# A change to a kernel

A Trainium2 kernel in raw Bass. Each change is traced through the code before it is run; then its result is given, and at the end why.

## The inputs

From the reference program:

~~~python
kernel_name = 'mk_gnn_ffn_d1_gnn_r8_31bff4'
~~~

The reference program's inputs, by name, type and shape:

~~~text
x: float32 [6250, 256]
src: int32 [100000]
dst: int32 [100000]
edge_weight: float32 [100000]
L0_gnn_W: float32 [4, 256, 64]
L0_gnn_a_self: float32 [4, 64]
L0_gnn_a_neigh: float32 [4, 64]
L0_gnn_bias: float32 [4, 64]
L0_ffn_Wr: float32 [256, 8]
L0_ffn_br: float32 [8]
L0_ffn_W1: float32 [8, 256, 512]
L0_ffn_b1: float32 [8, 512]
L0_ffn_W2: float32 [8, 512, 256]
L0_ffn_b2: float32 [8, 256]
L0_ffn_gamma: float32 [256]
L0_ffn_beta: float32 [256]
~~~

## The kernel

This version passes the check below. Parts that the changes do not touch are left out, as marked.

~~~python
from contextlib import ExitStack, contextmanager
import concourse.bass as bass
from concourse import mybir
F32 = mybir.dt.float32
BF16 = mybir.dt.bfloat16
I32 = mybir.dt.int32
U32 = mybir.dt.uint32
ALU = mybir.AluOpType
ACT = mybir.ActivationFunctionType
AX_X = mybir.AxisListType.X
P = 128
N_NODES, D = 6250, 256
N_EDGES = 100000
HEADS, F_OUT = 4, 64
# ... lines 15 to 21 left out
TILES = -(-N_NODES // P)
PADDED = TILES * P
LAST = N_NODES - (TILES - 1) * P
ROWS = 32
BUCKETS = -(-N_NODES // ROWS)
DIGIT = 16
COLS = N_EDGES // P
# ... lines 29 to 43 stand in the diff
class Link:
    def __init__(self, eng, sem):
        self.eng, self.sem, self.count, self.reg, self.per = eng, sem, 0, None, 0
    def at(self):
        return self.count if self.reg is None else self.reg * self.per + self.count
    def mark(self, ins):
        ins.then_inc(self.sem, 1)
# ... lines 51 to 54 left out
    def __call__(self, ins):
        self.wait(self.mark(ins))
    def restart(self):
        self.wait(self.at())
# ... lines 59 to 61 left out
    def loop(self, reg, times, per):
        first = self.count
        self.reg, self.per = reg, per
        yield
        assert self.count - first == per, (self.count - first, per)
        self.reg, self.count = None, first + times * per
def gnn_ffn(nc, x, src, dst, edge_weight, W, a_self, a_neigh, bias, Wr, br, W1, b1, W2, b2, gamma, beta, out,
            table, self_scores, sorted_edges, bucket_list, gathered_nodes):
    with ExitStack() as ctx:
        def sb(name, shape, dt=F32):
            return ctx.enter_context(nc.sbuf_tensor(name, shape, dt))
        def sem(name):
            return ctx.enter_context(nc.semaphore(name))
        X = sb("X", [P, TILES, D])
        big = sb("big", [P, BUCKETS * (F_OUT + 1)])
        mid = sb("mid", [P, RING * GROUP * TABLE])
        low = sb("low", [P, 8192])
        slots = sb("slots", [P, CHUNKS, 4], I32)
# ... lines 80 to 88 left out
        onehot = mid[:, 0:RANK_GROUP * BUCKETS // 2].bitcast(BF16).rearrange("p (k b) -> p k b", b=BUCKETS)
        bucket_all = mid[:, 2048:3072].bitcast(I32)
        spread = mid[0:DIGIT, 3072:3584].rearrange("p (k b) -> p k b", k=2)
# ... lines 92 to 120 left out
        iota_b = sb("iota_b", [P, 256], BF16)
        chunk_i = sb("chunk_i", [P, 8], I32)
        chunk_f = sb("chunk_f", [P, 8])
        ident = sb("ident", [P, P])
        ident_b = sb("ident_b", [P, P], BF16)
# ... lines 126 to 131 stand in the diff
        masked = sb("masked", [P, 1])
        cnt = sb("cnt", [DIGIT, 6, DIGIT])
# ... lines 134 to 140 stand in the diff
        pos_i = sb("pos_i", [P, 3, RANK_GROUP], I32)
        staged = sb("staged", [P, 2, RANK_GROUP * 4], I32)
        bucket_row = sb("bucket_row", [1, 1024], I32)
        reset = sb("reset", [P, CHUNKS])
        bucket_f = reset[:, 0:COLS_PAD]
        w_prod = sb("w_prod", [P, D])
        w_ext = sb("w_ext", [P, 2, D + 2 * HEADS])
        stats = sb("stats", [P, TILES, 6])
        moments = sb("moments", [P, 6, TILES])
        ss_nodes = sb("ss_nodes", [P, TILES, HEADS])
        ss_rows = sb("ss_rows", [P, BUCKETS, HEADS])
        idx = sb("idx", [P, RING * GROUP], I32)
        in_bucket = sb("in_bucket", [P, 2, P], BF16)
        ss_blocks = sb("ss_blocks", [P, 2, 16])
# ... lines 155 to 161 stand in the diff
        wr = sb("wr", [P, 2, EXPERTS])
        rt = sb("rt", [P, 16, EXPERTS])
# ... lines 164 to 169 left out
        bank = [ctx.enter_context(nc.psum_tensor(f"bank{i}", [P, 512], F32)) for i in range(7)]
# ... lines 171 to 178 left out
        scattered = [sem("scattered_a"), sem("scattered_b")]
        slots_loaded = sem("slots_loaded")
        buckets_stored = sem("buckets_stored")
        buckets_loaded = sem("buckets_loaded")
        table_stored = [sem("table_stored_a"), sem("table_stored_b")]
        ss_stored = sem("ss_stored")
        ss_loaded = sem("ss_loaded")
        rows_gathered = [sem(f"rows_gathered_{j}") for j in range(RING)]
# ... lines 187 to 190 left out
        vec_step = sem("vec_step")
        act_step = sem("act_step")
        pool_step = sem("pool_step")
        rows_cleared = sem("rows_cleared")
# ... lines 195 to 200 stand in the diff
        hist_ready = sem("hist_ready")
        hist_masked = sem("hist_masked")
        hist_folded = sem("hist_folded")
        totals_ready = sem("totals_ready")
# ... lines 205 to 211 stand in the diff
        buckets_known = sem("buckets_known")
        ranks_ready = sem("ranks_ready")
        records_staged = sem("records_staged")
        w_ext_ready = sem("w_ext_ready")
# ... lines 216 to 219 left out
        xn_turned = sem("xn_turned")
        xnT_ready = sem("xnT_ready")
        feats_ready = sem("feats_ready")
        table_built = sem("table_built")
        edge_start = sem("edge_start")
        indices_staged = sem("indices_staged")
        mask_built = sem("mask_built")
        in_bucket_built = sem("in_bucket_built")
        in_bucket_turned = sem("in_bucket_turned")
        in_bucketT_copied = sem("in_bucketT_copied")
        ss_summed = sem("ss_summed")
        scores_built = sem("scores_built")
        scores_turned = sem("scores_turned")
        max_ready = sem("max_ready")
        probsT_ready = sem("probsT_ready")
        shrink_ready = sem("shrink_ready")
# ... lines 236 to 238 left out
        parts_added = sem("parts_added")
# ... lines 240 to 253 left out
        def buckets_of(eng, g):
            at = slice(g * GROUP, (g + 1) * GROUP) if isinstance(g, int) else bass.ds(g * GROUP, GROUP)
            return nc.values_load_multi_w_load_instructions(
                bucket_row[0:1, at], engines=[eng.engine], min_val=0, max_val=BUCKETS - 1,
                skip_runtime_bounds_check_because="it counts the buckets that start at the chunk or before, less one")[1]
        def there(g):
            return not isinstance(g, int) or 0 <= g < GROUPS
        block = ctx.enter_context(nc.Block())
        @block.sync
        def _(sp):
            head = COLS * P
            for dram, tile in ((src, row_i), (dst, col_i), (edge_weight, wgt)):
                sp.dma_start(tile[:, 0:COLS], dram[0:head].rearrange("(p c) -> p c", p=P)).then_inc(edges_loaded, 16)
# ... lines 267 to 272 left out
            sp.dma_start(X[:, 0:TILES - 1, :], x[0:full, :].rearrange("(t p) d -> p t d", p=P)).then_inc(x_loaded, 16)
            sp.dma_start(X[0:LAST, TILES - 1, :], x[full:N_NODES, :]).then_inc(x_loaded, 16)
# ... lines 275 to 277 left out
            for k, a in enumerate((a_self, a_neigh)):
                sp.dma_start(a_all[:, k, :], a.rearrange("h o -> (h o)").partition_broadcast(P)).then_inc(weights_loaded, 16)
            for h in range(HEADS):
                sp.dma_start(bias_all[h * ROWS:(h + 1) * ROWS, :],
                             bias[h, :].partition_broadcast(ROWS)).then_inc(weights_loaded, 16)
            sp.dma_start(wr[:, :, :], Wr.rearrange("(k p) e -> p k e", p=P)).then_inc(weights_loaded, 16)
# ... lines 284 to 294 stand in the diff
                    sp.dma_start(table[bass.ds(i * (2 * P) + b * P, P), :], table_rows[:, b, :]).then_inc(table_stored[b], 16)
            sp.wait_ge(table_built, TILES)
            sp.dma_start(table[(TILES - 1) * P:PADDED, :], table_rows[:, 0, :]).then_inc(table_stored[0], 16)
            sp.dma_start(self_scores.rearrange("(t p) h -> p t h", p=P), ss_nodes[:, :, :]).then_inc(ss_stored, 16)
            sp.wait_ge(ss_stored, 16)
# ... lines 300 to 307 stand in the diff
                sp.wait_ge(nodes_built, g + 1)
                for h in range(HEADS):
# ... lines 310 to 313 left out
            sp.wait_ge(nodes_stored[0], 16 * HEADS * 7)
            sp.wait_ge(nodes_stored[1], 16 * HEADS * 7)
# ... lines 316 to 338 left out
            sp.dma_start(out[(TILES - 1) * P:N_NODES, :], fin[0:LAST, 0, :]).then_inc(out_stored, 16)
            sp.wait_ge(out_stored, 16 * 13)
        @block.gpsimd
        def _(pool):
            step = Link(pool, pool_step)
            pool.memset(row_i[:, COLS:COLS_PAD], -1).then_inc(rows_cleared, 1)
            pool.iota(pid_i[:, :], pattern=[[0, 1]], base=0, channel_multiplier=1).then_inc(iota_ready, 1)
            pool.iota(col_id[:, :], pattern=[[1, 256]], base=0, channel_multiplier=0).then_inc(iota_ready, 1)
            pool.iota(chunk_i[:, :], pattern=[[1, 8]], base=0, channel_multiplier=8).then_inc(iota_ready, 1)
# ... lines 348 to 355 left out
            pool.dma_start(sorted_edges.rearrange("(p c) w -> p c w", p=P), slots[:, :, :]).then_inc(slots_cleared, 16)
            pool.memset(table_rows[:, :, :], 1.0).then_inc(pool_cleared, 1)
            pool.memset(ss_blocks[:, :, :], 0.0).then_inc(pool_cleared, 1)
            pool.wait_ge(slots_cleared, 16)
            def scatter(g, b, n=RANK_GROUP):
                step(pool.tensor_copy(staged[:, b, 0:4 * n].rearrange("p (c w) -> p c w", w=4),
                                      rec_i[:, bass.ds(g * RANK_GROUP, n) if not isinstance(g, int)
# ... lines 363 to 388 stand in the diff
            pool.wait_ge(table_stored[1], 16 * (TILES // 2))
            def gather(g, j):
                at = slice(g * GROUP, (g + 1) * GROUP) if isinstance(g, int) else bass.ds(g * GROUP, GROUP)
                step(pool.tensor_copy(idx[:, GROUP * j:GROUP * (j + 1)], slots[:, at, 1]))
                pool.sem_inc(indices_staged, 1)
                for c in range(GROUP * j, GROUP * (j + 1)):
                    pool.indirect_dma_start(rows_ring[:, c, :], None, table,
                                            bass.IndirectOffsetOnAxis(ap=idx[:, c:c + 1], axis=0)
                                            ).then_inc(rows_gathered[j], 16)
            for j in range(RING):
                gather(j, j)
            with pool.Fori(1, GROUPS // RING) as i, step.loop(i - 1, GROUPS // RING - 1, RING):
                for j in range(RING):
                    pool.wait_ge(parts_ready, RING * i + (j - RING + 1))
                    pool.wait_ge(rows_gathered[j], i * (16 * GROUP))
                    gather(RING * i + j, j)
        @block.tensor
        def _(pe):
            pe.wait_ge(digits_ready, 1)
            lot_hist = bank[0][:, 0:P]
            hi_lots = big[:, 0:COLS_PAD * 8].bitcast(BF16)
            lo_lots = big[:, COLS_PAD * 8:COLS_PAD * 16].bitcast(BF16)
# ... lines 411 to 413 left out
            with pe.Fori(1, COLS_PAD // LOT // 7) as i:
                for k in range(7):
                    mm = pe.matmul(lot_hist, hi_lots[:, bass.ds(i * (7 * P) + k * P, P)],
                                   lo_lots[:, bass.ds(i * (7 * P) + k * P, P)], start=False, stop=False,
                                   skip_group_check=True)
                mm.then_inc(hist_ready, 1)
            pe.wait_ge(hist_masked, 1)
            pe.matmul(bank[1][0:DIGIT, 0:P], same_digit[:, :], hist[:, :], start=True, stop=True).then_inc(hist_folded, 1)
            pe.wait_ge(totals_ready, 1)
            pe.matmul(bank[1][0:DIGIT, 128:129], before[0:DIGIT, 0:DIGIT], cnt[:, 3, DIGIT - 1:DIGIT],
                      start=True, stop=True).then_inc(prefix_ready, 1)
# ... lines 425 to 442 stand in the diff
                    mm = pe.transpose(bank[b][:, k * P:(k + 1) * P], xn[:, b, k * P:(k + 1) * P], ident[:, :])
                mm.then_inc(xn_turned, 1)
            def project(n, b):
                pe.wait_ge(xnT_ready, n + 1)
                if not isinstance(n, int) or n >= 2:
                    pe.wait_ge(table_built, n - 1)
                for k in range(2):
# ... lines 450 to 464 stand in the diff
                if not isinstance(g, int) or g >= 1:
                    pe.wait_ge(in_bucketT_copied, g)
# ... lines 467 to 480 left out
            def turn_probs(g, b):
                pe.wait_ge(probsT_ready, g + 1)
                if not isinstance(g, int) or g >= 2:
                    pe.wait_ge(probs_copied, g - 1)
                for c in range(GROUP):
                    mm = pe.transpose(bank[2 + b][:, c * P:(c + 1) * P], probsT[:, b, c * P:(c + 1) * P], ident[:, :])
                mm.then_inc(probs_turned, 1)
            def sum_parts(g, j, b):
                pe.wait_ge(probs_copied, g + 1)
                if not isinstance(g, int) or g >= 2:
                    pe.wait_ge(parts_added, g - 1)
                for c in range(GROUP):
                    for h in range(HEADS):
                        mm = pe.matmul(bank[4 + b][h * ROWS:(h + 1) * ROWS, c * (F_OUT + 1):(c + 1) * (F_OUT + 1)],
                                       probs[:, b, c * P + h * ROWS:c * P + (h + 1) * ROWS],
                                       rows_ring[:, GROUP * j + c, h * (F_OUT + 1):(h + 1) * (F_OUT + 1)],
                                       start=True, stop=True, tile_position=(0, h * ROWS))
                mm.then_inc(parts_ready, 1)
            def edge_step(s, j):
# ... lines 500 to 513 stand in the diff
                edge_step(s, s)
# ... lines 515 to 521 stand in the diff
                pe.wait_ge(xn_ready, n + (TILES + 1))
                if not first:
                    pe.wait_ge(xnT_ready, n + (TILES - 1))
# ... lines 525 to 529 left out
                mm.then_inc(xn_turned, 1)
# ... lines 531 to 538 left out
            def hidden_layer(s, b, n):
                for f in range(8):
# ... lines 541 to 543 left out
                    at = slice(s * 512, s * 512 + n) if isinstance(s, int) else bass.ds(s * 512, n)
# ... lines 545 to 571 left out
        def _(act):
# ... lines 573 to 585 left out
            act.wait_ge(pool_cleared, 2)
            act.wait_ge(ss_loaded, 16 * GROUP)
            act.wait_ge(buckets_loaded, 32)
            def copy_in_bucket(g, b):
                if not isinstance(g, int) or g >= 2:
                    act.wait_ge(ss_summed, g - 1)
                    act.wait_ge(scores_built, g - 1)
                for c, k in enumerate(buckets_of(act, g)):
                    act.copy(ss_blocks[c * ROWS:(c + 1) * ROWS, b, c * HEADS:(c + 1) * HEADS].unsqueeze(1),
                             ss_rows[c * ROWS:(c + 1) * ROWS, bass.ds(k, 1), :])
                act.wait_ge(in_bucket_turned, g + 1)
                act.copy(in_bucketT[:, b, :], turned_b).then_inc(in_bucketT_copied, 1)
                act.activation(mask[:, b, :], in_bucket[:, b, :], ACT.Identity, scale=-MASKED,
                               bias=masked[:, 0:1]).then_inc(mask_built, 1)
            def copy_probs(g, b):
# ... lines 601 to 603 left out
                act.copy(probs[:, b, :], bank[2 + b][:, :]).then_inc(probs_copied, 1)
            def exponentials(g, j):
                b = j % 2
                act.wait_ge(max_ready, g + 1)
                if not isinstance(g, int) or g >= 2:
                    act.wait_ge(probs_turned, g - 1)
                for c in range(GROUP):
# ... lines 611 to 625 stand in the diff
            for s in range(RING):
                edge_step(s, s)
            with act.Fori(1, GROUPS // RING - 1) as i:
# ... lines 629 to 634 left out
            def copy_hnT(n, b, at):
                act.wait_ge(xn_turned, n + (TILES + 1))
                act.copy(hnT[:, :, at], bank[b][:, 0:D].rearrange("p (k n) -> p k n", k=2)).then_inc(xnT_ready, 1)
# ... lines 638 to 641 left out
            for k in range(3):
                act.wait_ge(exp_in, k + 1)
                n = 2 if k == 2 else EXPERTS
                act.activation(rt[:, 2 + k, 0:n], rt[:, 5 + k, 0:n], ACT.Exp).then_inc(exp_out, 1)
# ... lines 646 to 668 left out
        def _(vec):
            step = Link(vec, vec_step)
            vec.memset(X[96:P, TILES - 1, :], 0.0).then_inc(nodes_cleared, 1)
            vec.memset(ones[:, :], 1.0).then_inc(consts_ready, 1)
            vec.memset(eps[:, :], LN_EPS).then_inc(consts_ready, 1)
            vec.memset(masked[:, :], MASKED).then_inc(masked_ready, 1)
            vec.wait_ge(iota_ready, 5)
            vec.tensor_copy(iota_f[:, :], col_id[:, :]).then_inc(consts_ready, 1)
            vec.tensor_copy(iota_b[:, :], col_id[:, :]).then_inc(consts_ready, 1)
# ... lines 678 to 694 stand in the diff
            def one_hots(dest):
                step(vec.tensor_copy(digit_f, digit_i))
                return vec.tensor_tensor(dest, digit_f.unsqueeze(2).broadcast_to([P, COLS_PAD, DIGIT]), iota_16,
# ... lines 698 to 713 left out
            vec.tensor_tensor(hist[:, :], bank[0][:, 0:P], same_lot[:, :], ALU.mult).then_inc(hist_masked, 1)
# ... lines 715 to 720 left out
            vec.tensor_tensor_scan(cnt[:, 3, :], ones[0:DIGIT, 0:DIGIT], cnt[:, 2, :], 0.0, ALU.mult,
                                   ALU.add).then_inc(totals_ready, 1)
# ... lines 723 to 727 left out
            step(vec.tensor_tensor(spread[:, 0, :].rearrange("k (h l) -> k h l", l=DIGIT),
                                   cnt[:, 4, :].unsqueeze(1).broadcast_to([DIGIT, DIGIT, DIGIT]),
                                   ident[0:DIGIT, 0:DIGIT].unsqueeze(2).broadcast_to([DIGIT, DIGIT, DIGIT]), ALU.mult))
            vec.tensor_scalar(spread[:, 1, :], spread[:, 0, :], float(P), None, ALU.mult).then_inc(spread_ready, 1)
            vec.wait_ge(base_ready, 1)
# ... lines 733 to 776 stand in the diff
                step(vec.tensor_tensor(m[:, 1, :], even[:, :, 1], odd[:, :, 1], ALU.subtract))
                step(vec.tensor_tensor(m[:, 2, :], even[:, :, 2], odd[:, :, 2], ALU.add))
                step(vec.tensor_tensor(m[:, 1, :], m[:, 1, :], m[:, 1, :], ALU.mult))
                step(vec.tensor_scalar(m[:, 1, :], m[:, 1, :], 0.25, None, ALU.mult))
                vec.scalar_tensor_tensor(m[:, 3, :], m[:, 2, :], 1.0 / D, m[:, 1, :], ALU.mult,
                                         ALU.add).then_inc(var_ready, 1)
# ... lines 783 to 786 left out
            with vec.Fori(0, 7) as i:
                for t in range(7):
                    at = bass.ds(i * 7 + t, 1)
# ... lines 790 to 794 left out
            def normalize(t, b):
                at = slice(t, t + 1) if isinstance(t, int) else bass.ds(t, 1)
                vec.tensor_scalar(xn[:, b:b + 1, :], X[:, at, :], moments[:, 4, at], moments[:, 5, at],
                                  ALU.mult, ALU.add).then_inc(xn_ready, 1)
            def build_table(n, b):
                vec.wait_ge(feats_ready, n + 1)
                vec.tensor_copy(table_rows[:, b, 0:SN].rearrange("p (h f) -> p h f", h=HEADS)[:, :, 0:F_OUT],
                                bank[3 + b][:, 0:D].rearrange("p (h f) -> p h f", h=HEADS))
                at = slice(n, n + 1) if isinstance(n, int) else bass.ds(n, 1)
# ... lines 804 to 823 stand in the diff
            step(vec.tensor_scalar(reset[:, 1:CHUNKS], reset[:, 1:CHUNKS], -FLOOR - LEAST, LEAST, ALU.mult, ALU.add))
            vec.memset(reset[:, 0:1], -FLOOR).then_inc(edge_start, 1)
# ... lines 826 to 832 stand in the diff
            def build_in_bucket(g, b):
                if not isinstance(g, int) or g >= 2:
                    vec.wait_ge(mask_built, g - 1)
# ... lines 836 to 842 stand in the diff
                    if not isinstance(g, int) or g >= 1:
                        vec.wait_ge(parts_added, g)
# ... lines 845 to 852 stand in the diff
                else:
                    part_settled[0] = step.mark(ins)
# ... lines 855 to 862 stand in the diff
                    vec.wait_ge(ss_summed, s + 1)
                    vec.wait_ge(rows_gathered[j], (turn + 1) * (16 * GROUP))
                    z, lrelu, e = (ez[:, b, n, :].rearrange("p (c h) -> p c h", h=HEADS) for n in range(3))
# ... lines 866 to 872 left out
                if there(s):
# ... lines 874 to 878 left out
                    vec.tensor_tensor(scores[:, b, :].rearrange("p (c h r) -> p c h r", c=GROUP, h=HEADS),
                                      mask[:, b, :].rearrange("p (c r) -> p c r", r=ROWS).unsqueeze(2)
                                      .broadcast_to(shape),
                                      e.unsqueeze(3).broadcast_to(shape), ALU.add).then_inc(scores_built, 1)
                if there(s - 1):
                    m = (j - 1) % RING
                    least, prev = mx[:, 1 - b, 0:4], mx[:, 1 - b, 4:8]
                    if m == 0:
                        step.mark(vec.tensor_copy(neg_max[:, 0:1], neg_max[:, RING * GROUP:RING * GROUP + 1]))
                    before_it = neg_max[:, GROUP * m:GROUP * (m + 1)]
                    now = neg_max[:, GROUP * m + 1:GROUP * (m + 1) + 1]
# ... lines 890 to 898 left out
                if there(s - 1):
                    step.wait(settled)
                    settled = step.mark(vec.tensor_tensor(prev, reset[:, chunks(s - 1)], before_it, ALU.max))
                if there(s + 2):
                    build_in_bucket(s + 2, b)
# ... lines 904 to 911 stand in the diff
            for s in range(RING):
                edge_step(s, s)
            step.restart()
# ... lines 915 to 927 stand in the diff
            step(vec.reciprocal(rden[:, :], rden[:, :]))
            for g in range(14):
                b = g % 2
                if g >= 2:
                    vec.wait_ge(nodes_stored[b], 16 * HEADS * (g // 2))
                at, shape = slice(14 * g, 14 * g + 14), [P, 14, F_OUT]
# ... lines 934 to 937 left out
            for g in range(7):
                b = g % 2
                vec.wait_ge(nodes_loaded[b], 16 * (g // 2 + 1))
                at = slice(7 * g, 7 * g + 7)
                vec.tensor_tensor(X[:, at, :], X[:, at, :], gnn_in[:, b, :, :], ALU.add).then_inc(nodes_added, 1)
# ... lines 943 to 949 left out
            with vec.Fori(0, (TILES - 1) // 2) as i:
                for b in range(2):
                    vec.wait_ge(xn_turned, 2 * i + (TILES + b))
# ... lines 953 to 980 left out
            def finish(s, tiles):
                if not isinstance(s, int) or s >= 1:
                    vec.wait_ge(out_stored, s * 16)
                for t in range(tiles):
                    q = s * 4 + t
                    at = slice(q, q + 1) if isinstance(q, int) else bass.ds(q, 1)
# ... lines 987 to 998 left out
                at = slice(s * 4, s * 4 + tiles) if isinstance(s, int) else bass.ds(s * 4, tiles)
# ... lines 1000 to 1009 left out
def kernel(**inputs):
# ... lines 1011 to 1016 left out
    for name in _INS:
        a = _np.ascontiguousarray(inputs[name])
        arrays[f"in_{name}_dram"] = a
        args.append(nc.dram_tensor(f"in_{name}_dram", a.shape, _mybir.dt.from_np(a.dtype), kind="ExternalInput").ap())
    args.append(nc.dram_tensor("out_0_dram", (N_NODES, D), F32, kind="ExternalOutput").ap())
    for name, shape, dt in (("table", (PADDED, TABLE), F32), ("self_scores", (PADDED, HEADS), F32),
                            ("sorted_edges", (P * CHUNKS, 4), I32), ("bucket_list", (1024,), I32),
                            ("gathered_nodes", (PADDED, D), F32)):
        args.append(nc.dram_tensor(name, shape, dt).ap())
# ... lines 1026 to 1028 left out
~~~

## The check

Each version is built for the chip and then run in the instruction-level simulator with its race detector on. The run must end, and the outputs must be finite and agree with the reference within bounds. A version can fail by a data race, a semaphore race, a deadlock, NaN or inf, wrong values, a read of memory that it has not written, or a refusal by the build. The simulator fills memory that was never written with NaN and refuses most reads of bytes that still belong to an earlier tile.

## Change 1, to the kernel above

~~~diff
--- before.py
+++ after.py
@@ -29,15 +29,16 @@
 TAIL = N_EDGES - COLS * P
 COLS_PAD = 784
 LOT = P // DIGIT
-RANK_GROUP = 11
-RANK_GROUPS = COLS // RANK_GROUP
+RANK_GROUP = 16
+RANK_PAIRS = COLS // (2 * RANK_GROUP)
+RANK_LAST = COLS - RANK_PAIRS * 2 * RANK_GROUP + 1
 GROUP = 4
 RING = 6
 GROUPS = 246
 CHUNKS = GROUP * GROUPS
 TABLE = HEADS * (F_OUT + 1) + HEADS
 SN = HEADS * (F_OUT + 1)
-assert COLS == RANK_GROUP * RANK_GROUPS and RANK_GROUPS % 2 == 1
+assert RANK_LAST <= RANK_GROUP and 2 * RANK_PAIRS == TILES - 1
 assert (N_EDGES + BUCKETS * (P - 1)) // P <= CHUNKS
 assert GROUPS % RING == 0 and RING % 2 == 0
 assert D == 2 * P and HEADS * ROWS == P and HEADS * F_OUT == D
@@ -126,6 +127,7 @@
         before = sb("before", [P, P])
         before_b = sb("before_b", [P, P], BF16)
         rest_b = sb("rest_b", [P, P], BF16)
+        ones_b = sb("ones_b", [P, P], BF16)
         ones = sb("ones", [P, 256])
         same_digit = sb("same_digit", [P, DIGIT])
         eps = sb("eps", [P, 1])
@@ -134,7 +136,7 @@
         cnt_i = sb("cnt_i", [DIGIT, 2, DIGIT], I32)
         base = sb("base", [P, BUCKETS])
         rden = base
-        scratch = sb("scratch", [P, BUCKETS])
+        scratch = sb("scratch", [P, 2, BUCKETS])
         bucket_of = sb("bucket_of", [P, 8])
         bucket_of_i = sb("bucket_of_i", [P, 8], I32)
         pos = sb("pos", [P, RANK_GROUP])
@@ -155,7 +157,7 @@
         ez = sb("ez", [P, 2, 3, 16])
         mx = sb("mx", [P, 2, 12])
         neg_max = sb("neg_max", [P, RING * GROUP + 1])
-        shrink = sb("shrink", [P, 2, GROUP])
+        shrink = sb("shrink", [P, 3, GROUP])
         bias_all = sb("bias_all", [P, F_OUT])
         mean_col = sb("mean_col", [P, 2])
         mean_all = sb("mean_all", [P, 2, P])
@@ -195,6 +197,7 @@
         nodes_cleared = sem("nodes_cleared")
         iota_ready = sem("iota_ready")
         pool_cleared = sem("pool_cleared")
+        sums_cleared = sem("sums_cleared")
         consts_ready = sem("consts_ready")
         masked_ready = sem("masked_ready")
         digits_ready = sem("digits_ready")
@@ -205,7 +208,6 @@
         prefix_ready = sem("prefix_ready")
         spread_ready = sem("spread_ready")
         base_ready = sem("base_ready")
-        base_copied = sem("base_copied")
         onehot_built = sem("onehot_built")
         ranks_summed = sem("ranks_summed")
         ranks_read = sem("ranks_read")
@@ -284,11 +286,6 @@
             sp.dma_start(rt[:, 0, :], br.partition_broadcast(P)).then_inc(weights_loaded, 16)
             sp.dma_start(gb_all[:, 0, :], gamma.partition_broadcast(P)).then_inc(weights_loaded, 16)
             sp.dma_start(gb_all[:, 1, :], beta.partition_broadcast(P)).then_inc(weights_loaded, 16)
-            sp.wait_ge(buckets_known, 1)
-            sp.dma_start(bucket_list.rearrange("(p j) -> p j", p=P), bucket_of_i[:, :]).then_inc(buckets_stored, 16)
-            sp.wait_ge(buckets_stored, 16)
-            sp.dma_start(bucket_row[:, :], bucket_list.rearrange("(a c) -> a c", a=1)).then_inc(buckets_loaded, 16)
-            sp.dma_start(bucket_all[:, :], bucket_list.partition_broadcast(P)).then_inc(buckets_loaded, 16)
             with sp.Fori(0, (TILES - 1) // 2) as i:
                 for b in range(2):
                     sp.wait_ge(table_built, 2 * i + b + 1)
@@ -300,8 +297,13 @@
             for c in range(GROUP):
                 sp.dma_start(ss_rows[c * ROWS:(c + 1) * ROWS, :, :],
                              self_scores.rearrange("(b r) h -> r b h", r=ROWS)).then_inc(ss_loaded, 16)
-            sp.wait_ge(scattered[0], 16 * (RANK_GROUP * (RANK_GROUPS + 1) // 2 + 1))
-            sp.wait_ge(scattered[1], 16 * (RANK_GROUP * (RANK_GROUPS - 1) // 2))
+            sp.wait_ge(buckets_known, 1)
+            sp.dma_start(bucket_list.rearrange("(p j) -> p j", p=P), bucket_of_i[:, :]).then_inc(buckets_stored, 16)
+            sp.wait_ge(buckets_stored, 16)
+            sp.dma_start(bucket_row[:, :], bucket_list.rearrange("(a c) -> a c", a=1)).then_inc(buckets_loaded, 16)
+            sp.dma_start(bucket_all[:, :], bucket_list.partition_broadcast(P)).then_inc(buckets_loaded, 16)
+            sp.wait_ge(scattered[0], 16 * (RANK_GROUP * RANK_PAIRS + RANK_LAST))
+            sp.wait_ge(scattered[1], 16 * RANK_GROUP * RANK_PAIRS)
             sp.dma_start(slots[:, :, :], sorted_edges.rearrange("(p c) w -> p c w", p=P)).then_inc(slots_loaded, 16)
             for g in range(14):
                 b = g % 2
@@ -363,26 +365,21 @@
                                             else slice(g * RANK_GROUP, g * RANK_GROUP + n), :]))
                 pool.sem_inc(records_staged, 1)
                 for k in range(n):
-                    rows = P if n == RANK_GROUP else TAIL
+                    rows = TAIL if n == RANK_LAST and k == n - 1 else P
                     pool.indirect_dma_start(
                         sorted_edges, bass.IndirectOffsetOnAxis(ap=staged[0:rows, b, 4 * k + 3:4 * k + 4], axis=0),
                         staged[0:rows, b, 4 * k:4 * k + 4], None).then_inc(scattered[b], 16)
             for g in range(2):
                 pool.wait_ge(ranks_ready, g + 1)
                 scatter(g, g)
-            with pool.Fori(1, RANK_GROUPS // 2) as i, step.loop(i - 1, RANK_GROUPS // 2 - 1, 2):
+            with pool.Fori(1, RANK_PAIRS) as i, step.loop(i - 1, RANK_PAIRS - 1, 2):
                 for b in range(2):
                     pool.wait_ge(ranks_ready, 2 * i + b + 1)
                     pool.wait_ge(scattered[b], i * (16 * RANK_GROUP))
                     scatter(2 * i + b, b)
-            half = RANK_GROUPS // 2
-            pool.wait_ge(ranks_ready, RANK_GROUPS)
-            pool.wait_ge(scattered[0], half * 16 * RANK_GROUP)
-            scatter(RANK_GROUPS - 1, 0)
-            pool.wait_ge(ranks_ready, RANK_GROUPS + 1)
-            pool.wait_ge(scattered[0], (half + 1) * 16 * RANK_GROUP)
-            scatter(RANK_GROUPS, 0, 1)
-            pool.memset(big[:, :], 0.0).then_inc(pool_cleared, 1)
+            pool.wait_ge(ranks_ready, 2 * RANK_PAIRS + 1)
+            pool.wait_ge(scattered[0], RANK_PAIRS * 16 * RANK_GROUP)
+            scatter(2 * RANK_PAIRS, 0, RANK_LAST)
             pool.wait_ge(slots_loaded, 16)
             pool.wait_ge(edge_start, 2)
             pool.wait_ge(table_stored[0], 16 * (TILES + 1) // 2)
@@ -425,18 +422,21 @@
             pe.wait_ge(spread_ready, 1)
             pe.matmul(bank[1][:, 256:256 + BUCKETS], ones[0:DIGIT, 0:P], spread[:, 0, 0:BUCKETS],
                       start=True, stop=True).then_inc(base_ready, 1)
-            running = bank[2][:, 0:BUCKETS]
-            pe.matmul(running, ones[0:DIGIT, 0:P], spread[:, 1, 0:BUCKETS], start=True, stop=False, skip_group_check=True)
+            running = [bank[2][:, 0:BUCKETS], bank[5][:, 0:BUCKETS]]
+            for r in running:
+                pe.matmul(r, ones[0:DIGIT, 0:P], spread[:, 1, 0:BUCKETS], start=True, stop=False, skip_group_check=True)
             def rank(n, k):
+                own = running[k % 2]
+                def add(weights, at):
+                    return pe.matmul(own, weights[:, :], onehot[:, at % RANK_GROUP, :], start=False, stop=False,
+                                     skip_group_check=True)
+                if not isinstance(n, int) or n >= 2:
+                    pe.wait_ge(ranks_read, n - 1)
+                    add(rest_b, k - 2)
                 pe.wait_ge(onehot_built, n + 1)
-                pe.matmul(running, before_b[:, :], onehot[:, k, :], start=False, stop=False,
-                          skip_group_check=True).then_inc(ranks_summed, 1)
-                pe.wait_ge(ranks_read, n + 1)
-                pe.matmul(running, rest_b[:, :], onehot[:, k, :], start=False, stop=False, skip_group_check=True)
-            with pe.Fori(0, RANK_GROUPS) as i:
-                for k in range(RANK_GROUP):
-                    rank(i * RANK_GROUP + k, k)
-            rank(COLS, 0)
+                if not isinstance(n, int) or n >= 1:
+                    add(ones_b, k - 1)
+                add(before_b, k).then_inc(ranks_summed, 1)
             def turn(n, b):
                 pe.wait_ge(xn_ready, n + 1)
                 for k in range(2):
@@ -450,15 +450,23 @@
                     mm = pe.matmul(bank[3 + b][:, 0:D + 2 * HEADS], xnT[:, b, k * P:(k + 1) * P], w_ext[:, k, :],
                                    start=(k == 0), stop=(k == 1))
                 mm.then_inc(feats_ready, 1)
+            for n in range(2 * RANK_GROUP):
+                rank(n, n % RANK_GROUP)
             pe.wait_ge(w_ext_ready, 1)
-            turn(0, 0)
             for n in range(2):
-                turn(n + 1, 1 - n)
+                turn(n, n)
                 project(n, n)
-            with pe.Fori(1, (TILES - 1) // 2) as i:
+            with pe.Fori(1, RANK_PAIRS) as i:
                 for b in range(2):
-                    turn(2 * i + b + 1, 1 - b)
-                    project(2 * i + b, b)
+                    for k in range(RANK_GROUP):
+                        rank(i * (2 * RANK_GROUP) + (b * RANK_GROUP + k), k)
+                        if k == 3:
+                            turn(2 * i + b, b)
+                        if k == 9:
+                            project(2 * i + b, b)
+            for k in range(RANK_LAST):
+                rank(2 * RANK_PAIRS * RANK_GROUP + k, k)
+            turn(TILES - 1, 0)
             project(TILES - 1, 0)
             def turn_in_bucket(g, b):
                 pe.wait_ge(in_bucket_built, g + 1)
@@ -500,14 +508,14 @@
                 b = j % 2
                 if there(s + 1):
                     turn_in_bucket(s + 1, 1 - b)
+                if there(s - 3):
+                    sum_parts(s - 3, (j - 3) % RING, 1 - b)
                 if there(s - 2):
-                    sum_parts(s - 2, (j - 2) % RING, b)
+                    turn_probs(s - 2, b)
                 if there(s):
                     turn_scores(s, b)
                 if there(s + 1):
                     sum_ss(s + 1, 1 - b)
-                if there(s - 1):
-                    turn_probs(s - 1, 1 - b)
             turn_in_bucket(0, 0)
             sum_ss(0, 0)
             for s in range(RING):
@@ -515,7 +523,7 @@
             with pe.Fori(1, GROUPS // RING - 1) as i:
                 for j in range(RING):
                     edge_step(RING * i + j, j)
-            for s in range(GROUPS - RING, GROUPS + 2):
+            for s in range(GROUPS - RING, GROUPS + 3):
                 edge_step(s, s % RING)
             mean_sum = bank[6][:, 0:2]
             def turn_tokens(n, b, rows, first=False):
@@ -611,15 +619,15 @@
                     e = act.activation(probsT[:, b, c * P:(c + 1) * P], bank[b][:, c * P:(c + 1) * P], ACT.Exp,
                                        bias=neg_max[:, GROUP * j + 1 + c:GROUP * j + 2 + c])
                 e.then_inc(probsT_ready, 1)
-                if not isinstance(g, int) or g >= 2:
-                    act.wait_ge(parts_added, g - 1)
-                act.activation(shrink[:, b, :], mx[:, b, 8:12], ACT.Exp).then_inc(shrink_ready, 1)
+                if not isinstance(g, int) or g >= 3:
+                    act.wait_ge(parts_added, g - 2)
+                act.activation(shrink[:, j % 3, :], mx[:, b, 8:12], ACT.Exp).then_inc(shrink_ready, 1)
             def edge_step(s, j):
                 b = j % 2
+                if there(s + 1):
+                    copy_in_bucket(s + 1, 1 - b)
                 if there(s - 2):
                     copy_probs(s - 2, b)
-                if there(s + 1):
-                    copy_in_bucket(s + 1, 1 - b)
                 if there(s - 1):
                     exponentials(s - 1, (j - 1) % RING)
             copy_in_bucket(0, 0)
@@ -678,17 +686,18 @@
             vec.tensor_copy(chunk_f[:, :], chunk_i[:, :]).then_inc(consts_ready, 1)
             vec.tensor_copy(ident_b[:, :], ident[:, :]).then_inc(consts_ready, 1)
             vec.tensor_copy(before_b[:, :], before[:, :]).then_inc(consts_ready, 1)
+            vec.memset(ones_b[:, :], 1.0).then_inc(consts_ready, 1)
             vec.tensor_scalar(rest_b[:, :], before[:, :], -1.0, 1.0, ALU.mult, ALU.add).then_inc(consts_ready, 1)
             vec.tensor_scalar(pid_d[:, 0:1], pid_i[:, :], 4, None, ALU.arith_shift_right).then_inc(consts_ready, 1)
             vec.tensor_scalar(pid_d[:, 1:2], pid_i[:, :], DIGIT - 1, None, ALU.bitwise_and).then_inc(consts_ready, 1)
             vec.tensor_scalar(col_hi[:, :], col_id[:, 0:P], 4, None, ALU.arith_shift_right).then_inc(consts_ready, 1)
-            vec.wait_ge(consts_ready, 11)
+            vec.wait_ge(consts_ready, 12)
             step(vec.tensor_copy(pid_f[:, :], pid_d[:, :]))
             step(vec.tensor_copy(col_hf[:, :], col_hi[:, :]))
             vec.tensor_scalar(same_lot[:, :], col_hf[:, :], pid_f[:, 0:1], None, ALU.is_equal).then_inc(consts_ready, 1)
             vec.tensor_scalar(same_digit[:, :], iota_f[:, 0:DIGIT], pid_f[:, 1:2], None,
                               ALU.is_equal).then_inc(consts_ready, 1)
-            vec.wait_ge(consts_ready, 13)
+            vec.wait_ge(consts_ready, 14)
             vec.wait_ge(edges_loaded, 48)
             vec.wait_ge(tail_loaded, 48)
             iota_16 = iota_f[:, 0:DIGIT].unsqueeze(1).broadcast_to([P, COLS_PAD, DIGIT])
@@ -733,44 +742,42 @@
             step(vec.tensor_copy(base[:, :], bank[1][:, 256:256 + BUCKETS]))
             def build_onehot(n, k):
                 at = slice(n, n + 1) if isinstance(n, int) else bass.ds(n, 1)
-                vec.tensor_scalar(onehot[:, k, :], iota_b[:, 0:BUCKETS], bucket_f[:, at], None,
+                vec.tensor_scalar(onehot[:, k % RANK_GROUP, :], iota_b[:, 0:BUCKETS], bucket_f[:, at], None,
                                   ALU.is_equal).then_inc(onehot_built, 1)
             def read_rank(n, k):
                 at = slice(n, n + 1) if isinstance(n, int) else bass.ds(n, 1)
+                if not isinstance(n, int) or n >= 2:
+                    vec.wait_ge(ranks_read, n - 1)
                 vec.wait_ge(ranks_summed, n + 1)
-                vec.scalar_tensor_tensor(scratch[:, :], iota_b[:, 0:BUCKETS], bucket_f[:, at], bank[2][:, 0:BUCKETS],
-                                         ALU.is_equal, ALU.mult, accum_out=pos[:, k:k + 1]).then_inc(ranks_read, 1)
+                vec.scalar_tensor_tensor(scratch[:, k % 2, :], iota_b[:, 0:BUCKETS], bucket_f[:, at],
+                                         bank[5 if k % 2 else 2][:, 0:BUCKETS], ALU.is_equal, ALU.mult,
+                                         accum_out=pos[:, k:k + 1]).then_inc(ranks_read, 1)
             def place(first, n):
+                vec.wait_ge(ranks_read, first + n)
                 step(vec.tensor_copy(pos_i[:, 0, 0:n], pos[:, 0:n]))
                 step(vec.tensor_scalar(pos_i[:, 1, 0:n], pos_i[:, 0, 0:n], P - 1, None, ALU.bitwise_and))
                 step(vec.tensor_scalar(pos_i[:, 2, 0:n], pos_i[:, 0, 0:n], 7, None, ALU.arith_shift_right))
                 at = slice(first, first + n) if isinstance(first, int) else bass.ds(first, n)
                 vec.scalar_tensor_tensor(rec_i[:, at, 3], pos_i[:, 1, 0:n], float(CHUNKS), pos_i[:, 2, 0:n],
                                          ALU.mult, ALU.add).then_inc(ranks_ready, 1)
-            build_onehot(0, 0)
-            with vec.Fori(0, RANK_GROUPS) as i, step.loop(i, RANK_GROUPS, 3):
+            for n in range(2):
+                build_onehot(n, n)
+            for g in range(2):
                 for k in range(RANK_GROUP):
-                    build_onehot(i * RANK_GROUP + (k + 1), (k + 1) % RANK_GROUP)
-                    if k:
-                        vec.wait_ge(ranks_read, i * RANK_GROUP + k)
-                    read_rank(i * RANK_GROUP + k, k)
-                vec.wait_ge(ranks_read, (i + 1) * RANK_GROUP)
-                place(i * RANK_GROUP, RANK_GROUP)
-            read_rank(COLS, 0)
-            vec.wait_ge(ranks_read, COLS + 1)
-            place(COLS, 1)
-            for j in range(8):
-                step(vec.scalar_tensor_tensor(scratch[:, :], base[:, :], chunk_f[:, j:j + 1], ones[:, 0:BUCKETS],
-                                              ALU.is_le, ALU.mult, accum_out=bucket_of[:, j:j + 1]))
-            vec.tensor_scalar(bucket_of_i[:, :], bucket_of[:, :], -1.0, None, ALU.add).then_inc(buckets_known, 1)
+                    build_onehot(g * RANK_GROUP + k + 2, k + 2)
+                    read_rank(g * RANK_GROUP + k, k)
+                place(g * RANK_GROUP, RANK_GROUP)
             vec.wait_ge(weights_loaded, 16 * 12)
             for k in range(2):
                 step(vec.tensor_copy(w_ext[:, k, 0:D], w_in[:, k, :]))
                 for at, a in ((D, 1), (D + HEADS, 0)):
                     step(vec.tensor_tensor(w_prod[:, :], w_in[:, k, :], a_all[:, a, :], ALU.mult))
-                    step(vec.tensor_reduce(w_ext[:, k, at:at + HEADS], w_prod[:, :].rearrange("p (h o) -> p h o", h=HEADS),
-                                           AX_X, ALU.add))
-            vec.memset(scratch[:, 0:1], 0.0).then_inc(w_ext_ready, 1)
+                    folded = vec.tensor_reduce(w_ext[:, k, at:at + HEADS],
+                                               w_prod[:, :].rearrange("p (h o) -> p h o", h=HEADS), AX_X, ALU.add)
+                    if k == 1 and a == 0:
+                        folded.then_inc(w_ext_ready, 1)
+                    else:
+                        step(folded)
             def layer_norm_terms(stats, m, which):
                 even, odd = stats[:, :, 0:3], stats[:, :, 3:6]
                 step(vec.tensor_tensor(m[:, 0, :], even[:, :, 1], odd[:, :, 1], ALU.add))
@@ -804,20 +811,36 @@
                 vec.tensor_copy(ss_nodes[:, at, :], bank[3 + b][:, D + HEADS:D + 2 * HEADS].unsqueeze(1))
                 vec.tensor_copy(table_rows[:, b, SN:TABLE], bank[3 + b][:, D:D + HEADS]).then_inc(table_built, 1)
             vec.wait_ge(pool_cleared, 1)
-            normalize(0, 0)
-            normalize(1, 1)
-            build_table(0, 0)
-            vec.wait_ge(xn_turned, 1)
-            normalize(2, 0)
-            build_table(1, 1)
-            with vec.Fori(1, (TILES - 1) // 2) as i:
+            for n in range(2):
+                normalize(n, n)
+            for n in range(2):
+                build_table(n, n)
+            with vec.Fori(1, RANK_PAIRS) as i, step.loop(i - 1, RANK_PAIRS - 1, 6):
                 for b in range(2):
-                    vec.wait_ge(xn_turned, 2 * i + b)
-                    normalize(2 * i + b + 1, 1 - b)
-                    vec.wait_ge(table_stored[b], i * 16)
-                    build_table(2 * i + b, b)
+                    for k in range(RANK_GROUP):
+                        n = i * (2 * RANK_GROUP) + (b * RANK_GROUP + k)
+                        build_onehot(n + 2, k + 2)
+                        read_rank(n, k)
+                        if k == 0:
+                            vec.wait_ge(xn_turned, 2 * i + (b - 1))
+                            normalize(2 * i + b, b)
+                        if k == 12:
+                            vec.wait_ge(table_stored[b], i * 16)
+                            build_table(2 * i + b, b)
+                    place(i * (2 * RANK_GROUP) + b * RANK_GROUP, RANK_GROUP)
+            for k in range(RANK_LAST):
+                if k + 2 < RANK_LAST:
+                    build_onehot(2 * RANK_PAIRS * RANK_GROUP + k + 2, k + 2)
+                read_rank(2 * RANK_PAIRS * RANK_GROUP + k, k)
+            place(2 * RANK_PAIRS * RANK_GROUP, RANK_LAST)
+            normalize(TILES - 1, 0)
             vec.wait_ge(table_stored[0], 16 * (TILES // 2))
             build_table(TILES - 1, 0)
+            vec.memset(big[:, :], 0.0).then_inc(sums_cleared, 1)
+            for j in range(8):
+                step(vec.scalar_tensor_tensor(scratch[:, 0, :], base[:, :], chunk_f[:, j:j + 1], ones[:, 0:BUCKETS],
+                                              ALU.is_le, ALU.mult, accum_out=bucket_of[:, j:j + 1]))
+            vec.tensor_scalar(bucket_of_i[:, :], bucket_of[:, :], -1.0, None, ALU.add).then_inc(buckets_known, 1)
             vec.wait_ge(buckets_loaded, 32)
             step(vec.tensor_tensor(reset[:, 1:CHUNKS], bucket_all[:, 1:CHUNKS], bucket_all[:, 0:CHUNKS - 1],
                                    ALU.not_equal))
@@ -826,7 +849,8 @@
             vec.memset(neg_max[:, RING * GROUP:RING * GROUP + 1], -FLOOR).then_inc(edge_start, 1)
             vec.wait_ge(edge_start, 2)
             vec.wait_ge(slots_loaded, 16)
-            vec.wait_ge(pool_cleared, 3)
+            vec.wait_ge(pool_cleared, 2)
+            vec.wait_ge(sums_cleared, 1)
             iota_rows = iota_f[:, 0:ROWS].unsqueeze(1).broadcast_to([P, GROUP, ROWS])
             def chunks(g):
                 return slice(g * GROUP, (g + 1) * GROUP) if isinstance(g, int) else bass.ds(g * GROUP, GROUP)
@@ -836,7 +860,7 @@
                 vec.tensor_tensor(in_bucket[:, b, :].rearrange("p (c r) -> p c r", r=ROWS),
                                   slots_f[:, chunks(g), 0:1].broadcast_to([P, GROUP, ROWS]), iota_rows,
                                   ALU.is_equal).then_inc(in_bucket_built, 1)
-            def add_part(g, b, c, k):
+            def add_part(g, j, c, k):
                 if c == 0:
                     vec.wait_ge(parts_ready, g + 1)
                     vec.wait_ge(shrink_ready, g + 1)
@@ -845,8 +869,8 @@
                 else:
                     step.wait(part_settled[0])
                 here = sums[:, bass.ds(k, 1), :]
-                ins = vec.scalar_tensor_tensor(here, here, shrink[:, b, c:c + 1],
-                                               bank[4 + b][:, c * (F_OUT + 1):(c + 1) * (F_OUT + 1)].unsqueeze(1),
+                ins = vec.scalar_tensor_tensor(here, here, shrink[:, j % 3, c:c + 1],
+                                               bank[4 + j % 2][:, c * (F_OUT + 1):(c + 1) * (F_OUT + 1)].unsqueeze(1),
                                                ALU.mult, ALU.add)
                 if c == GROUP - 1:
                     ins.then_inc(parts_added, 1)
@@ -855,8 +879,8 @@
             part_settled, coming = [0], []
             def edge_step(s, j):
                 b = j % 2
-                add = (lambda c: add_part(s - 3, 1 - b, c, k[c])) if there(s - 3) else (lambda c: None)
-                k = coming.pop() if there(s - 3) else None
+                add = (lambda c: add_part(s - 4, (j - 4) % RING, c, k[c])) if there(s - 4) else (lambda c: None)
+                k = coming.pop() if there(s - 4) else None
                 settled = None
                 if there(s):
                     turn = s // RING if isinstance(s, int) else i_now[0]
@@ -904,8 +928,8 @@
                 if there(s - 1):
                     step.wait(settled)
                     vec.tensor_tensor(mx[:, 1 - b, 8:12], now, prev, ALU.subtract).then_inc(max_ready, 1)
-                if there(s - 2):
-                    coming.append(buckets_of(vec, s - 2))
+                if there(s - 3):
+                    coming.append(buckets_of(vec, s - 3))
             i_now = [0]
             for g in range(2):
                 build_in_bucket(g, g)
@@ -915,13 +939,13 @@
             coming.clear()
             with vec.Fori(1, GROUPS // RING - 1) as i:
                 i_now[0] = i
-                coming.append(buckets_of(vec, RING * i - 3))
+                coming.append(buckets_of(vec, RING * i - 4))
                 for j in range(RING):
                     edge_step(RING * i + j, j)
                 coming.clear()
                 step.restart()
-            coming.append(buckets_of(vec, GROUPS - RING - 3))
-            for s in range(GROUPS - RING, GROUPS + 3):
+            coming.append(buckets_of(vec, GROUPS - RING - 4))
+            for s in range(GROUPS - RING, GROUPS + 4):
                 edge_step(s, s % RING)
             vec.wait_ge(parts_added, GROUPS)
             step(vec.tensor_scalar(rden[:, :], sums[:, :, F_OUT], 1e-30, None, ALU.max))
~~~

### Trace

1. The diff, in order.
- Constants: `RANK_GROUP` 16, `RANK_PAIRS`, `RANK_LAST`, new assert.
- Buffers: new `ones_b`; `scratch` becomes `[P, 2, BUCKETS]`; `shrink` gets 3 slots. `onehot`, `pos`, `pos_i` and `staged` grow with `RANK_GROUP`.
- Semaphores: `sums_cleared` added, `base_copied` removed.
- SP: the bucket list transfer moves behind the table stores; new `scattered` totals.
- Pool: scatter counts change, and the `big` memset leaves.
- PE: two running sums (banks 2 and 5), ranks interleaved with `turn`/`project`; `sum_parts` lags 3, `turn_probs` lags 2.
- ACT: copy order swapped, `shrink[j % 3]`.
- DVE: `consts_ready` 12/14, ranks interleaved with the table, `big` memset, `add_part` lags 4.

2. Constants. COLS = 781, so RANK_PAIRS = 24 and RANK_LAST = 781 - 768 + 1 = 14. TILES = 49, so 2*24 = 48 satisfies the assert. `onehot` takes 16*196/2 = 1568 words of `mid`, below `bucket_all` at 2048. Aliases in the omitted lines cannot be judged. Named growth is about 256 + 784 + 16 + 20 + 60 + 160 = 1296 bytes per partition. The total cannot be formed from the printed lines.

3. Does the two-bank rank give the right number? Both banks start from `spread[:, 1]`. Column 0 adds before(0) on bank 2. Column 1 adds ones(0) and before(1) on bank 5. Column 2 adds rest(0), ones(1) and before(2) on bank 2. `rest_b` is 1 - before, so rest plus before is a whole column. Column n holds all columns below n plus its own prefix. For k=0, `(k-2) % 16` is slot 14, which holds column n-2. The values are right.

4. PSUM safety of the ranks. `rank(n)` waits for `ranks_read` at n-1, meaning the read of n-2 on the same bank is complete, before its first write. While DVE reads bank 2, PE can write only bank 5. Each bank has one `start=True`; the Trainium skill's PSUM page says that clears bits only in its own bank, so the transposes (0, 1) and projections (3, 4) disturb neither sum.

5. `onehot` reuse. At n=14 DVE builds column 16 into slot 0, last used by `rank(2)`. The preceding `read_rank(13)` waited for `ranks_summed` 14, so rank 13 is complete. In general column n-14 was last used by rank n-12. The builds reach 769 in the loop (n=767), and the tail builds 770 to 781 for k=0..11, 782 in all. The last `rank(781)` waits for 782.

6. `scratch` and `pos`. Slot k%2 is rewritten only after `ranks_read` n-1. `place` waits for first+n, and its first step waits before `pos` is rewritten. The loop body has 2 places of 3 steps, which is 6, matching `step.loop(i - 1, 23, 6)`. `normalize` and `build_table` show no step.

7. Pool scatter. Each full group gives 16*16 = 256 increments. Trip i=1 waits for 256, i=23 for 5888, and the last group for 6144. SP waits for 16*(384+14) and 16*384, which match the issues. `ranks_ready` reaches 2+46+1 = 49. Only column 781 takes TAIL = 32 rows, and n=14 cannot be mistaken for 16.

8. Constants. The new memset makes the count 12 before the first wait and two more make 14. `ones_b` is complete before `digits_ready`, which PE waits on before any rank.

9. Can the interleave deadlock? For i=1, b=0: DVE normalizes tile 2 after column 32, waiting for `xn_turned` 1. PE turns tile 2 after rank 35 and projects it after rank 41, waiting for `xnT_ready` 3 and `table_built` 1. DVE builds table 2 after column 44, when PE has passed the projection. `table_stored[0]` 16 comes from SP's tile 0 store, which no longer waits for buckets. In trip 23, tile 47 follows the same pattern. No cycle appears.

10. Buffers of that interleave. `turn(n)` shows no wait on its bank, yet `project(n-2)` already waited for `xnT_ready` n-1, so ACT's copy out of the bank is complete. `normalize(48, 0)` has no wait, but DVE has waited for `ranks_summed` 782, issued after `turn(46)`. The Trainium skill's TensorE page says matmuls complete in program order, so `xn[0]` is free. `w_ext_ready` now rides on the last reduce, and earlier writers were stepped.

11. The moved `big` memset. The histogram reads of `big` ended before `hist_masked`. `pool_cleared` still reaches 2 through `table_rows` and `ss_blocks`, and `sums_cleared` covers the third. SP's `buckets_known` wait comes after table 48, which does not need buckets. DVE and ACT then wait for `buckets_loaded` 32. Gathers into `mid` wait for `edge_start`, after the last rank and the `bucket_all` reads.

12. Edge pipeline at step s. PE: `sum_parts(s-3)` needs `probs_copied` s-2 from ACT step s-1 and `parts_added` s-4 from DVE step s-1. `turn_probs(s-2)` needs exponentials of s-2, ACT step s-1. `turn_scores(s)` needs DVE step s, which itself needs PE and ACT step s-1. ACT's first item needs only PE's first item of step s; its `copy_probs(s-2)` follows PE's transpose; exponentials of s-1 need `parts_added` s-3, from DVE step s. The order is acyclic.

13. Slots. `shrink` g%3 is rewritten after `parts_added` g-2, so part g-3 is consumed. Bank 4+g%2 is rewritten after `parts_added` g-1, and the add reads the same parity. `rows_ring`: gather g waits for `parts_ready` g-5, so `sum_parts(g-6)` is complete.

14. Is `mx[:, 1-b, 8:12]` now unprotected? The old add at lag 3 waited for shrink of s-3 before that rewrite; the new one covers only s-4. However, DVE step s waits for `ss_summed` s+1. That needs `in_bucketT_copied` s+1 from ACT step s-1, issued after the shrink activation of s-3. The PSUM page calls ScalarE's queue strict FIFO, and the `ss_blocks` copies already depend on that same increment. The read is covered.

15. Ends. DVE preloads buckets 6i-4 (2 for i=1) and 236 before s=240. Its range ends at s=249, adding 245. PE ends at 248, summing 245. ACT's unchanged tail is not printed, but its lags are unchanged. `part_settled` stays within a group.

16. Weighing: counts, orders and slots close. The riskiest new access is the `mx` rewrite, closed by `vec.wait_ge(ss_summed, s + 1)` through ACT's order. What remains is hidden aliasing, above all of the larger `onehot`, and the space total. The forecast is a pass.

Verdict before the run: it passes the check (chance of passing: 82 in 100).

### Result

The version failed with a data race.

~~~text
RaceCondition: Single-core race (core 0)
WRITE(mx) without proper synchronization with prior op READ(mx) which is Activation instruction #2989, but this WRITE is only synchronized with Activation instructions through #2988.
Prior Instruction I-3710 : ACT Activation wait:S[parts_added]>=241 out=[dt.float32@shrink_set:[[12, 128], [1, 4]]] in=[dt.float32@mx_set+20:[[24, 128], [1, 4]], 0, 1, 0] func=ActivationFunctionType.Exp  update:S[shrink_ready]++1
Current Instruction I-6065 : DVE TensorTensor wait:S[vec_step]>=61 out=[dt.float32@mx_set+20:[[24, 128], [1, 4]]] in=[dt.float32@neg_max_set+21:[[25, 128], [1, 4]], dt.float32@mx_set+16:[[24, 128], [1, 4]]] op=AluOpType.subtract  update:S[max_ready]++1
~~~

## Trying a fix

DVE TensorTensor I-6065 writes `mx[:, 1, 8:12]` (`mx_set+20`). ACT's shrink Activation I-3710, #2989, reads it; DVE is ordered only behind ACT #2988, likely the last Exp before it. I-3710 waits for `parts_added` 241, which is g - 2, so g = 243. The next writer of that slot is for group 245, at DVE step 246. Step 14 of the trace relied on `vec.wait_ge(ss_summed, s + 1)`, but that stands under `if there(s)`, false at 246. Before the change, `add_part(s - 3, ...)` waited there for `shrink_ready` 244; at lag 4 it waits only for 243. This repair orders the write behind the shrink of s - 3. A wait for `shrink_ready` s - 2 directly before the subtract does so in every step, and keeps the new lag.

~~~diff
--- before.py
+++ after.py
@@ -928,4 +928,6 @@
                 if there(s - 1):
                     step.wait(settled)
+                    if not isinstance(s, int) or s >= 3:
+                        vec.wait_ge(shrink_ready, s - 2)
                     vec.tensor_tensor(mx[:, 1 - b, 8:12], now, prev, ALU.subtract).then_inc(max_ready, 1)
                 if there(s - 3):
~~~

At step 246 the wait asks for `shrink_ready` 244, the increment of I-3710, so the read is over before the write. The shrink of s - 3 belongs to ACT step s - 2 and needs `parts_added` s - 5, given in DVE step s - 2, so no cycle arises. Later increments come from ACT in order. The group 245 write is the last, so no other tail write lacks cover. A fault in unprinted lines could still be hidden. Chance of passing: 88 in 100.

The patched version passed the check.

The run confirms that the order behind group 243's shrink was the missing one and that the check finds nothing else; the patched version was not run on a chip. The patch cures the fault and gives up none of the change. Before step 246 the new wait asks for what `ss_summed` already ensures by the chain of step 14, so it adds no order there; that chain runs through `sum_ss`, whose lines are left out. By the same reading a wait for step 246 alone, under `if isinstance(s, int) and s == GROUPS`, would also do (not run).

## Why change 1 failed

The message's rule decides: a write needs an order after the earlier read. Before the change, `add_part` itself waited at lag 3 for the shrink of s-3, in the drain steps too, so the later write in the same step was safe.

The Trainium skill's architecture overview calls unsynchronised concurrent access a real hazard, so a chip could form a wrong shrink factor for group 243 (not run).

The trace in hindsight. Step 14 raised exactly this question and closed it wrongly: "DVE step s waits for `ss_summed` s+1". In the steady state the argument stands: `copy_in_bucket(s)` in ACT step s-1 follows the shrink of s-3. It was never run for the drain steps, although the `mx` write is guarded by `there(s - 1)` and the wait by `there(s)`.

Even the last `in_bucketT_copied`, from `copy_in_bucket(245)`, is issued in ACT step 244 before `exponentials(243)`, so it could not cover that shrink.

Step 15 visited the ends, but counted only adds, sums and preloads, not the waits that fall away there. Step 16 then named the right access and cited the same wait without its range. The printed `there`, the range to `GROUPS + 4` and both guards showed the gap.

To carry over. When a pipeline consumer is moved one step later, list the buffers its old wait protected and re-prove each in every step, the drain steps included, where the guard on the substitute wait can be false while the guard on the write is still true.
